# A change to a kernel

A Trainium2 kernel in raw Bass. Each change is traced through the code before it is run; then its result is given, and at the end why.

## The inputs

The reference program's inputs, by name, type and shape:

~~~text
x: float32 [6250, 256]
src: int32 [106250]
dst: int32 [106250]
L0_gnn_W_l: float32 [256, 256]
L0_gnn_W_r: float32 [256, 256]
L0_gnn_att: float32 [4, 64]
L0_gnn_bias: float32 [256]
L0_gnn_W1: float32 [256, 256]
L0_gnn_b1: float32 [256]
L0_gnn_W2: float32 [256, 256]
L0_gnn_b2: float32 [256]
L0_gnn_gamma1: float32 [256]
L0_gnn_beta1: float32 [256]
L0_gnn_gamma2: float32 [256]
L0_gnn_beta2: float32 [256]
L0_ffn_Wg: float32 [256, 8]
L0_ffn_bg: float32 [8]
L0_ffn_W1: float32 [8, 256, 512]
L0_ffn_b1: float32 [8, 512]
L0_ffn_W2: float32 [8, 512, 256]
L0_ffn_b2: float32 [8, 256]
~~~

## The kernel

This version passes the check below. Parts that the changes do not touch are left out, as marked.

~~~python
import itertools
from contextlib import ExitStack
import concourse.bass as bass
import numpy as np
from concourse import mybir
F32 = mybir.dt.float32
BF16 = mybir.dt.bfloat16
F32R = mybir.dt.float32r
I32 = mybir.dt.int32
U32 = mybir.dt.uint32
ALU = mybir.AluOpType
ACT = mybir.ActivationFunctionType
AX = mybir.AxisListType
P = 128
N = 6250
D = 256
DH = D // P
H = 4
C = D // H
# ... lines 20 to 30 left out
T = 32
NU = T // 2
# ... lines 33 to 46 left out
XC = C + 2
XW = H * XC
PARTS = 2
# ... lines 50 to 58 left out
BATCH = 2 * P
# ... lines 60 to 79 left out
def tiles(engine, n, front, unroll, body, start=0):
# ... lines 81 to 90 left out
def wait_past(engine, semaphore, value):
    if isinstance(value, int) and value <= 0:
        return
    engine.wait_ge(semaphore, value)
# ... lines 95 to 99 left out
def heads_of(row):
    return row.rearrange("p (h w) -> p h w", w=XC)
def in_heads(row):
    return row.rearrange("p (h c) -> p h c", c=C)
def prepare_edges(nc, k):
    with ExitStack() as ctx:
        sb = lambda name, shape, dt=F32: ctx.enter_context(nc.sbuf_tensor(name, shape, dt))
        sem = lambda name: ctx.enter_context(nc.semaphore(name))
# ... lines 108 to 110 left out
        turn_ps = ctx.enter_context(nc.psum_tensor("p_turn_ps", [P, 512], F32))
# ... lines 112 to 117 left out
        odd = sb("p_odd", [P, P])
# ... lines 119 to 141 left out
        last = sb("p_last", [NCH, T + 2])
        go_on = sb("p_go_on", [NCH, T + 1])
        single = sb("p_single", [NCH, T + 1])
        fresh = sb("p_fresh", [NCH, H, T])
        gates = sb("p_gates", [NCH, GATES], BF16)
        blank = sb("p_blank", [1, 2])
        w_att = sb("w_att", [P, DH, D])
# ... lines 149 to 152 left out
        rel_ready, src_ready, turned, ends_turned = sem("p_rel_s"), sem("p_src_s"), sem("p_turned"), sem("p_ends_turned")
# ... lines 154 to 156 left out
        with nc.Block(no_gpsimd_drain=True) as block:
# ... lines 158 to 199 left out
            def _(act):
# ... lines 201 to 205 left out
                act.dma_start(k.att_all[:, :], k.att.rearrange("h c -> (h c)").partition_broadcast(P)).then_inc(k.w_in, 16)
                for a, w in enumerate((k.W_l, k.W_r)):
                    for h in range(DH):
                        act.dma_start(heads_of(k.w_ext[:, a, h, :])[:, :, 0:C],
                                      w[h * P:(h + 1) * P].rearrange("p (n c) -> p n c", c=C)).then_inc(k.w_in, 16)
# ... lines 211 to 215 left out
                for a, b in ((0, NT // 2), (NT // 2, NT)):
                    nc.scalar.copy(k.acc[:, a:b, :], k.iota_row[:, 0:1][:, :, None].to_broadcast([P, b - a, XW]))
# ... lines 218 to 220 left out
            def _(pool):
# ... lines 222 to 229 left out
                for a, rows in enumerate((k.dst_tab, k.src_tab)):
                    pool.sem_inc(k.taken, 1)
# ... lines 232 to 236 left out
            def _(dve):
# ... lines 238 to 247 left out
                link(nc.vector.tensor_scalar(k.ident[:, :], k.iota_row[:, :], k.iota_col[:, 0:1], None, ALU.is_equal))
# ... lines 249 to 251 left out
                dve.wait_ge(turned, 1)
                link(nc.vector.tensor_copy(cols[:, :], turn_ps[:, 0:2 * P:P]))
                nc.vector.tensor_copy(odd[:, :], turn_ps[:, P:2 * P]).then_inc(patterned, 1)
# ... lines 255 to 257 left out
                nc.vector.tensor_tensor(below[:, :, :], edge[:, None, :].to_broadcast([P, Q, NT - 1]),
                                        last_f[:, :, None].to_broadcast([P, Q, NT - 1]), ALU.is_gt).then_inc(patterned, 1)
# ... lines 260 to 264 left out
                link(nc.vector.tensor_tensor(past[:, :, :], unit[:, :, None].to_broadcast(shape),
                                             starts[:, None, :].to_broadcast(shape), ALU.is_ge))
# ... lines 267 to 275 left out
                for h in range(DH):
                    half = heads_of(k.w_ext[:, 0, h, :])
                    link(nc.vector.scalar_tensor_tensor(w_att[:, h, :].rearrange("p (h c) -> p h c", c=C), half[:, :, 0:C], SLOPE,
                                                        k.att_all[:, :].rearrange("p (h c) -> p h c", c=C), ALU.mult, ALU.mult))
                    link(nc.vector.tensor_reduce(half[:, :, C], w_att[:, h, :].rearrange("p (h c) -> p h c", c=C), AX.X, ALU.add))
                    link(nc.vector.tensor_scalar(half[:, :, C + 1], half[:, :, C], -1.0, None, ALU.mult))
                    link(nc.vector.memset(heads_of(k.w_ext[:, 1, h, :])[:, :, C:XC], 0.0))
                att = heads_of(k.att_ext[:, :])
                nc.vector.tensor_scalar(k.att_cols[:, :], k.att_all[:, :], 1.0 - SLOPE, None, ALU.mult)
                nc.vector.memset(att[:, :, C:C + 1], 1.0)
                nc.vector.memset(att[:, :, C + 1:XC], -1.0)
                nc.vector.tensor_scalar(att[:, :, 0:C], k.att_all[:, :].rearrange("p (h c) -> p h c", c=C), 1.0 - SLOPE, None,
# ... lines 288 to 299 left out
                nc.vector.tensor_tensor(rel[:, :, :], slot_f[:, 0], blk_at[:, :, None].to_broadcast([P, SG, P]),
# ... lines 301 to 314 left out
                link(nc.vector.tensor_tensor(rise[:, :, 1:NU], rise[:, :, 1:NU],
                                             rise_bit[:, None, 1:NU].to_broadcast([SG, P // 2 // NU, NU - 1]), ALU.mult))
# ... lines 317 to 321 left out
                for g in range(2):
                    n = min(4, SG - 4 * g)
                    at = slice(4 * g * P, (4 * g + n) * P)
                    dve.wait_ge(turned, 2 + g)
                    nc.vector.tensor_scalar(k.neg_rel[:, at], rel_ps[:, g, 0:n * P], -1.0, None, ALU.mult)
                for g in range(2):
                    n = min(4, SG - 4 * g)
                    at = slice(4 * g * P, (4 * g + n) * P)
                    dve.wait_ge(turned, 4 + g)
# ... lines 331 to 335 left out
                for h in range(H):
# ... lines 337 to 349 left out
                dve.wait_ge(turned, 6)
                nc.vector.tensor_copy(k.fresh[:, :], fresh_ps[:, 0:NCH])
            @block.tensor
            def _(pe):
                pe.wait_ge(patterned, 1)
                for i in range(2):
                    last = nc.tensor.transpose(turn_ps[:, i * P:(i + 1) * P], pattern[:, i, :], k.ident[:, :])
                last.then_inc(turned, 1)
                pe.wait_ge(patterned, COMPARED)
                nc.tensor.matmul(count_ps[:, 0:Q * (NT - 1)], odd[:, :], below[:, :, :].rearrange("p q b -> p (q b)"),
                                 start=True, stop=True).then_inc(counted, 1)
                pe.wait_ge(ends_ready, 1)
                for i, column in enumerate((ends[:, 0], ends[:, 1], blk[:, :])):
                    last = nc.tensor.transpose(ends_ps[:, i * P:(i + 1) * P], column, k.ident[:, :])
                last.then_inc(ends_turned, 1)
                for out, rows, ready in ((rel_ps, rel[:, :, :], rel_ready), (src_ps, slot_f[:, 1], src_ready)):
                    pe.wait_ge(ready, 1)
                    for g in range(2):
                        for q in range(4 * g, min(4 * g + 4, SG)):
                            last = nc.tensor.transpose(out[:, g, (q % 4) * P:(q % 4 + 1) * P], rows[:, q, :], k.ident[:, :])
                        last.then_inc(turned, 1)
                pe.wait_ge(words_then_gates, 2)
                nc.tensor.matmul(fresh_ps[:, 0:NCH], fresh[:, :, :].rearrange("c h t -> c (h t)"), k.ident[0:NCH, 0:NCH],
                                 start=True, stop=True).then_inc(turned, 1)
# ... lines 374 to 378 left out
def norm_scale(nc, link, st, mean, rstd, tmp, root):
    half = D // 2
# ... lines 381 to 384 left out
    link(nc.vector.scalar_tensor_tensor(tmp[:, 0, :], tmp[:, 1, :], 0.5 / half, tmp[:, 0, :], ALU.mult, ALU.add))
# ... lines 386 to 395 left out
def project_nodes(nc, k):
# ... lines 397 to 400 left out
    with ExitStack() as ctx:
        sb = lambda name, shape, dt=F32: ctx.enter_context(nc.sbuf_tensor(name, shape, dt))
        pb = lambda name, shape: ctx.enter_context(nc.psum_tensor(name, shape, F32))
        sem = lambda name: ctx.enter_context(nc.semaphore(name))
        x_all, w_ext, mean, rstd, tmp = k.x_all, k.w_ext, k.ln_mean, k.ln_rstd, k.ln_tmp
        z_sb = sb("z_sb", [P, RING, D])
        zt_sb = sb("zt_sb", [P, 2, 2, P])
        xl_sb = sb("xl_sb", [P, ROWS, XW])
        xr_sb = sb("xr_sb", [P, ROWS, XW])
        parts = sb("xr_parts", [P, ROWS, PARTS, D])
        f_sb = sb("f_sb", [P, 2, XW])
        g_sb = sb("g_sb", [P, 2, XW])
        zt_ps = pb("zt_ps", [P, 2, 512])
        xl_ps = pb("xl_ps", [P, 2, 512])
        xr_ps = pb("xr_ps", [P, 2, 512])
# ... lines 416 to 420 left out
        with nc.Block(no_gpsimd_drain=True) as block:
            @block.sync
            def _(sp):
# ... lines 424 to 430 left out
                for h in range(H):
# ... lines 432 to 434 left out
                sp.wait_ge(k.fixed, 16 * (2 + 2 * H))
# ... lines 436 to 445 left out
            def _(dve):
# ... lines 447 to 465 left out
                def low_part(t, s):
                    dve.wait_ge(high_ready, t + 1)
                    values = heads_of(xr_sb[:, s, :])[:, :, 0:C]
                    nc.vector.tensor_tensor(in_heads(parts[:, s, 1, :]).bitcast(F32R), values, in_heads(parts[:, s, 0, :]),
# ... lines 470 to 489 left out
            def _(act):
                def take_zt(t, s):
# ... lines 492 to 494 left out
                    nc.scalar.copy(zt_sb[:, s % 2], zt_ps[:, s % 2, 0:D].rearrange("p (h n) -> p h n", h=2)).then_inc(zt_taken, 1)
                    act.dma_start(k.z_rows[bass.ds(t * P, P), :], z_sb[:, s]).then_inc(z_kept[s], 16)
                def take_x(t, s):
# ... lines 498 to 500 left out
                    nc.scalar.copy(xl_sb[:, s, :], xl_ps[:, s % 2, 0:XW]).then_inc(x_ready, 1)
                    nc.scalar.copy(xr_sb[:, s, :], xr_ps[:, s % 2, 0:XW]).then_inc(x_ready, 1)
                    if not isinstance(t, int) or t >= 1:
                        high_part(t - 1, (s - 1) % ROWS)
                def high_part(t, s):
                    act.wait_ge(x_ready, 2 * t + 2)
                    nc.scalar.copy(in_heads(parts[:, s, 0, :]).bitcast(F32R), heads_of(xr_sb[:, s, :])[:, :, 0:C]).then_inc(high_ready, 1)
# ... lines 508 to 519 left out
            def _(pe):
                def turn(t, s):
                    pe.wait_ge(z_ready, t + 1)
                    wait_past(pe, zt_taken, t - 1)
                    for h in range(2):
                        last = nc.tensor.transpose(zt_ps[:, s % 2, h * P:(h + 1) * P], z_sb[:, s, h * P:(h + 1) * P],
                                                   k.ident[:, :])
                    last.then_inc(zt_done, 1)
                def project(t, s):
                    pe.wait_ge(zt_taken, t + 1)
                    wait_past(pe, x_ready, 2 * t - 2)
                    for a, out in enumerate((xl_ps, xr_ps)):
                        for h in range(2):
                            last = nc.tensor.matmul(out[:, s, 0:XW], zt_sb[:, s, h, :], w_ext[:, a, h, :],
                                                    start=(h == 0), stop=(h == 1))
                    last.then_inc(mm_done, 1)
                turn(0, 0)
                def both(t, s):
                    turn(t + 1, (s + 1) % RING)
# ... lines 539 to 541 left out
def pack_blocks(nc, k, link, rows, bits, bit):
# ... lines 543 to 550 left out
    link(nc.vector.tensor_tensor(bits[:, :, 1:NU], bits[:, :, 1:NU], bit[:, None, 1:NU].to_broadcast([1, NCH + 2, NU - 1]),
# ... lines 552 to 563 left out
def attend(nc, k):
    QT = 4
    QUADS = T // QT
    RING = 2 * NU
    LEAD = 5
    MSG = 22
    XR = 8
# ... lines 571 to 580 stand in the diff
        sem = lambda name: ctx.enter_context(nc.semaphore(name))
        xl_e = k.ring
        idx = sb("a_idx", [P, 2, T], I32)
        xr_w = sb("a_xr_w", [P, XR, PARTS, D])
        rel_bc = sb("a_rel_bc", [P, 2, 2, QT, P], BF16)
        far_n = sb("a_far_n", [P, QT, P])
        far_e = sb("a_far_e", [P, QT, P])
        hot_n = sb("a_hot_n", [P, 2, QT, P], F32R)
        hot_e = sb("a_hot_e", [P, 2, QT, P])
        pos = sb("a_pos", [P, 2, 2, D])
        lg = sb("a_lg", [P, H, T])
        linear = sb("a_linear", [P, H, T])
# ... lines 593 to 601 left out
        expo = sb("a_expo", [P, 2, P])
# ... lines 603 to 608 left out
        fade = sb("a_fade", [P, 1])
        faded = sb("a_faded", [P, H + 1])
        lane = sb("a_lane", [P, H + 1])
        off_lane = sb("a_off_lane", [P, H + 1])
        spot = sb("a_spot", [P, 2, P])
# ... lines 614 to 623 stand in the diff
                                                                         sem("a_far_e_s"), sem("a_hot_e_s"))
        landed = [sem(f"a_landed{q}") for q in range(LANDS)]
        xr_in = [sem(f"a_xr_in{q}") for q in range(XR)]
        rel_in = [sem(f"a_rel_in{q}") for q in range(2)]
        gate_in = sem("a_gate_in")
        f_done, settled, lg_ready = sem("a_f_s"), sem("a_settled"), sem("a_lg_s")
        rows_done, soft, expo_ready, faded_ready = sem("a_rows"), sem("a_soft"), sem("a_expo_s"), sem("a_faded_s")
        spot_ready, linear_ready = sem("a_spot_s"), sem("a_linear_s")
        turned, exs_ready, msg_ready, sum_done, added = (sem("a_turned"), sem("a_exs_s"), sem("a_msg_s"), sem("a_sum_s"),
# ... lines 633 to 661 left out
        with nc.Block(no_gpsimd_drain=True) as block:
            @block.gpsimd
            def _(pool):
                def gather(c, p, h):
# ... lines 666 to 671 left out
                    pool.sem_inc(k.taken, 1)
# ... lines 673 to 686 left out
            def _(sp):
                def loads(c, p):
# ... lines 689 to 691 left out
                    for j in range(QUADS):
                        row_of = [nc.sync.compute_val(blocks[2 * j + g]) for g in range(2)]
                        for g in range(2):
# ... lines 695 to 697 left out
                            sp.dma_start(xr_w[:, h % XR].rearrange("p a w -> p (a w)"), rows.rearrange("o p w -> (o p) w")).then_inc(xr_in[h % XR], 16)
# ... lines 699 to 705 left out
            def _(act):
                def indices(c, half):
                    nc.scalar.copy(idx[:, half, :], k.src_e[:, bass.ds(c * T, T)]).then_inc(idx_ready, 1)
# ... lines 709 to 722 left out
                def hot_nodes(c, j):
                    act.wait_ge(far_n_ready, c * QUADS + (j + 1))
                    wait_past(act, f_done, c * NU + 2 * (j - 1))
                    nc.scalar.activation(hot_n[:, j % 2], far_n[:, :, :], ACT.Relu, scale=-1.0,
                                         bias=k.one[:, 0:1]).then_inc(hot_n_ready, 1)
                def near_edges(c, j):
                    wait_past(act, hot_e_ready, c * QUADS + j)
                    if j == 0:
                        nc.scalar.copy(near_rel[:, :], k.neg_rel[:, bass.ds(c * T, T)]).then_inc(far_e_ready, 1)
# ... lines 732 to 735 left out
                def hot_edges(c, j):
                    act.wait_ge(far_e_ready, c * (T + 1) + ((j + 1) * QT + 1))
                    wait_past(act, sum_done, c * NU + 2 * (j - 1))
                    nc.scalar.activation(hot_e[:, j % 2], far_e[:, :, :], ACT.Relu, scale=-1.0,
                                         bias=k.one[:, 0:1]).then_inc(hot_e_ready, 1)
                def linear_parts(c, half):
                    act.wait_ge(f_done, c * NU)
                    wait_past(act, rows_done, c - 1)
                    act.sem_inc(k.taken, 1)
                    nc.scalar.copy(linear[:, :, :], half.rearrange("p t (h w) -> p h t w", w=XC)[:, :, :, C]).then_inc(linear_ready, 1)
# ... lines 746 to 749 left out
                    act.wait_ge(sides_ready, 3 * c - 1)
                    nc.scalar.activation(side[:, :, :], side[:, :, :], ACT.Copy, scale=-NEG).then_inc(sides_ready, 1)
                def exponents(c):
                    act.wait_ge(soft, (c - 1) * SOFT + 12)
                    nc.scalar.activation(expo[:, 0], below_peak[:, :], ACT.Exp).then_inc(expo_ready, 1)
# ... lines 755 to 766 stand in the diff
                        other, ring = (c + 1) % 2, xl_e[:, (c + 1) % 2 * T:(c + 1) % 2 * T + T, :]
                    else:
                        other = ring_half(mybir.EngineType.Activation, c)[1]
                        ring = xl_e.rearrange("p (s t) w -> p s t w", s=2)[:, bass.ds(other, 1)].rearrange("p o t w -> p (o t) w")
                        other = bass.ds(other, 1)
                    for j in range(QUADS):
                        last = j + 1 == QUADS
                        quad = (c + last, (j + 1) % QUADS) if has_logits(c + last) else None
                        edges = behind(c, 2 * j + 3, SUM)
                        if edges:
                            edges = edges[0], edges[2] // 2
                        if quad:
                            near_nodes(*quad)
                            hot_nodes(*quad)
# ... lines 781 to 783 left out
                                    relative_rows(*ahead)
                        if soft_in and j == 0:
                            linear_parts(c, ring)
                            side_masks(c)
                        if soft_in and j == 3:
                            exponents(c)
# ... lines 790 to 797 stand in the diff
                            gates_of(c)
                        if j == 4 and has_logits(c + 1):
                            if not isinstance(c, int) or c > 0:
                                act.wait_ge(f_done, c * NU)
                            target = idx[:, other, :]
                            nc.scalar.copy(target if isinstance(c, int) else target.rearrange("p o t -> p (o t)"),
# ... lines 804 to 811 left out
            def _(dve):
                def make_masks():
# ... lines 814 to 819 left out
                    nc.vector.memset(off_lane[:, H:H + 1], -NEG)
                    nc.vector.tensor_scalar(lane[:, H:H + 1], k.iota_row[:, 0:1], k.iota_col[:, 0:1], None, ALU.is_equal)
                    nc.vector.tensor_scalar(lane[:, 0:H], k.iota_row[:, 0:P:T], k.iota_col[:, 0:1], None, ALU.is_equal).then_inc(masks, 1)
                def make_cut_back():
                    dve.wait_ge(masks, 1)
                    nc.vector.tensor_scalar(off_lane[:, 0:H], lane[:, 0:H], 1.0, NEG, ALU.subtract, ALU.mult)
                    nc.vector.tensor_copy(cut_back[:, :, 1:P], cut[:, :, P - 1:0:-1]).then_inc(masks, 1)
# ... lines 827 to 833 stand in the diff
                        dve.wait_ge(added, sums[0] * NU + (sums[2] + 1))
                    else:
                        dve.wait_ge(settled, c * NU + (h + 1))
                    if h == 0:
                        wait_past(dve, rows_done, c)
# ... lines 839 to 849 stand in the diff
                    if alone:
                        wait_past(dve, added, n)
                    if hh == 0:
                        softmax(cc, 3, block)
# ... lines 854 to 860 stand in the diff
                        ins.then_inc(soft, 1)
                    def after(i):
                        wait_past(dve, soft, did + i)
                    g_in, g_pass, b_in, b_pass = gate_views(gate[:, :])
                    cut_c = cut[:, bass.ds(cc, 1), :].rearrange("p o e -> p (o e)")
                    from_before, from_behind = reach_t[:, 0, T - 1:T], reach_t[:, 1, 0:1]
                    if part == 0:
                        wait_past(dve, turned, cc)
                        node = ends[:, 0, bass.ds(cc, 1)]
                        nc.vector.tensor_scalar(spot[:, 0], k.iota_row[:, :], node, None, ALU.is_equal).then_inc(spot_ready, 1)
                        nc.vector.tensor_scalar(spot[:, 1], k.iota_row[:, :], node, None, ALU.not_equal).then_inc(spot_ready, 1)
                        dve.wait_ge(rows_done, cc + 1)
                        done(1, nc.vector.tensor_tensor_scan(run[:, :], cut_c, lgr_ps, -NEG, ALU.add, ALU.max))
                        after(1)
                        dve.wait_ge(masks, 2)
                        done(2, nc.vector.tensor_tensor_scan(top[:, ::-1], cut_back[:, bass.ds(cc, 1), :].rearrange("p o e -> p (o e)"), run[:, ::-1], -NEG, ALU.add,
                                                             ALU.max))
                    if part == 1:
                        after(2)
                        done(3, nc.vector.transpose(edge_t[:, :, :], top[:, :].rearrange("p (b t) -> p b t", t=T)[:, 0:P // T:P // T - 1]))
                        dve.wait_ge(gate_in, cc * 16 + 16)
# ... lines 882 to 892 left out
                    if part == 2:
                        dve.wait_ge(sides_ready, 3 * cc + 3)
# ... lines 895 to 899 left out
                        done(12, nc.vector.tensor_tensor(below_peak[:, :], lgr_ps, peak[:, :], ALU.subtract))
                        done(13, nc.vector.scalar_tensor_tensor(expo[:, 1], cut_c, -1.0 / NEG, peak[:, :], ALU.mult, ALU.mult))
                        done(14, nc.vector.tensor_tensor(fade[:, :], from_before, peak[:, 0:1], ALU.subtract))
                    if part == 3:
                        dve.wait_ge(turned, cc + 1)
                        at = k.acc[:, bass.ds(block, 1), :].rearrange("p o (h w) -> p (o h) w", w=XC)
                        done(15, nc.vector.tensor_tensor(at[:, :, 0:C + 1], at[:, :, 0:C + 1],
                                                         fade_ps[:, 0:H, None].to_broadcast([P, H, C + 1]), ALU.mult))
                        done(16, nc.vector.tensor_scalar(at[:, :, C + 1], at[:, :, C + 1], fade_ps[:, H:H + 1], None, ALU.mult))
                def step(c):
                    first = isinstance(c, int) and c == 0
                    if not first:
                        word = nc.values_load_multi_w_load_instructions(k.words[:, bass.ds(c, 1)], engines=[mybir.EngineType.DVE],
                                                                        min_val=0, max_val=2 * WORD_HALF - 1)[1][0]
                        blocks = blocks_of(word)
                    if isinstance(c, int):
                        halves = [xl_e[:, (c + b) % 2 * T:(c + b) % 2 * T + T, :] for b in range(2)]
                    else:
                        odd = word // WORD_HALF
                        halves = [xl_e.rearrange("p (s t) w -> p s t w", s=2)[:, bass.ds(s, 1)].rearrange("p o t w -> p (o t) w")
                                  for s in (odd, (odd + 1) & 1)]
                    for h in range(NU):
                        sums = behind(c, h, SUM)
                        if has_logits(c):
                            settle(c, h)
                        if sums:
                            add_up(sums[0], sums[2], blocks[h], not has_logits(c))
                        msgs = behind(c, h, MSG)
                        if msgs:
                            messages(msgs[0], halves[msgs[1] % 2], msgs[2])
                        if has_logits(c):
                            logits_of(c, h, sums)
                        if softmax_in(c) and 1 <= h <= 3:
                            softmax(c - 1, h - 1)
                        if first and h == 2:
                            make_masks()
                        if first and h == 4:
                            make_cut_back()
# ... lines 938 to 940 left out
            @block.tensor
            def _(pe):
                def logits_of(c, p, h):
                    j, g = h // 2, h % 2
                    if g == 0:
# ... lines 946 to 978 stand in the diff
                    pe.wait_ge(spot_ready, 2 * cc + 2)
                    nc.tensor.matmul(fade_ps, spot[:, 0], faded[:, :], start=True, stop=False)
                    nc.tensor.matmul(fade_ps, spot[:, 1], lane[:, :], start=False, stop=True)
                    for a in range(2):
                        last = nc.tensor.transpose(turn_ps[:, a * P:(a + 1) * P], expo[:, a], k.ident[:, :])
                    last.then_inc(turned, 1)
                def step(c, p):
                    for h in range(NU):
                        if has_logits(c):
                            logits_of(c, p, h)
                        if softmax_in(c) and h == 1:
                            turn_logits(c - 1)
                        if softmax_in(c) and h == 6:
                            turn_weights(c - 1)
                        sums = behind(c, h, SUM)
                        if sums:
                            sums_of(sums[0], (p + sums[1]) % 2, sums[2])
                steps(pe, step)
def batch_scale(nc, link, stats, par, scale, tmp, root):
    for h in range(DH):
        link(nc.vector.bn_aggr(tmp[:, h, 0:2], stats[:, h]))
    link(nc.vector.tensor_copy(tmp[:, :, 2], tmp[:, :, 1]))
# ... lines 1001 to 1005 left out
def join_heads(nc, k):
    B = 2
    STEPS = (NT + B - 1) // B
    RING = 4
    with ExitStack() as ctx:
        sb = lambda name, shape, dt=F32: ctx.enter_context(nc.sbuf_tensor(name, shape, dt))
        pb = lambda name, shape: ctx.enter_context(nc.psum_tensor(name, shape, F32))
        sem = lambda name: ctx.enter_context(nc.semaphore(name))
        par = sb("j_par", [P, 2, DH])
        bias = sb("j_bias", [P, DH])
        over = sb("j_over", [P, NT, H])
        share = sb("j_share", [P, NT, H])
        peak = sb("j_peak", [P, NT, H])
        tops = sb("j_tops", [P, 2, NT, H])
        xl = sb("j_xl", [P, RING, B, XW])
        z = sb("j_z", [P, RING, B, D])
        own = sb("j_own", [P, 2, B, D])
        mean = sb("j_mean", [P, 2, B, D])
        stats = sb("j_stats", [P, DH, STEPS, 6])
        tmp = sb("j_tmp", [P, DH, 4])
        turn_ps = pb("j_turn_ps", [P, 2, DH, B * P])
# ... lines 1027 to 1030 left out
        even_ready, odd_ready, scaled, turned, kept, did = (sem("j_even_s"), sem("j_odd_s"), sem("j_scaled"), sem("j_turned"),
                                                            sem("j_kept"), sem("j_did"))
        heads = lambda a: a.rearrange("p u (h c) -> p u h c", c=C)
        tiles_in = lambda i: min(B, NT - i * B)
        with nc.Block(no_gpsimd_drain=True) as block:
            @block.sync
            def _(sp):
                def load(i, s):
                    wait_past(sp, turned, i - (RING - 1))
# ... lines 1040 to 1056 left out
            def _(dve):
                link = link_on(dve, k)
                acc = k.acc[:, :, :].rearrange("p b (h w) -> p b h w", w=XC)
                spent, own_logit = acc[:, :, :, C], k.own[:, 0:NT, :]
                link(nc.vector.tensor_scalar(peak[:, :, :], spent, 0.5, 1.0, ALU.is_gt, ALU.subtract))
                link(nc.vector.scalar_tensor_tensor(tops[:, 0], peak[:, :, :], NEG, acc[:, :, :, C + 1], ALU.mult, ALU.add))
# ... lines 1063 to 1071 left out
                def scale(i):
                    n, s = tiles_in(i), i % 2
                    rows = acc[:, i * B:i * B + n, :, 0:C]
                    wait_past(dve, turned, i - 1)
                    nc.vector.tensor_tensor(heads(mean[:, s, 0:n]), rows,
                                            over[:, i * B:i * B + n, :][:, :, :, None].to_broadcast([P, n, H, C]),
                                            ALU.mult).then_inc(scaled, 1)
                def odd_messages(i):
# ... lines 1080 to 1082 left out
                    for h in range(H):
                        at = slice(h * C, (h + 1) * C)
                        nc.vector.scalar_tensor_tensor(own[:, i % 2, 1, at], xl[:, s, 1, h * XC:h * XC + C], share[:, t, h:h + 1],
# ... lines 1086 to 1105 left out
            def _(act):
# ... lines 1107 to 1109 left out
                def even_messages(i):
                    s, t = i % RING, i * B
                    act.wait_ge(xl_in[s], i // RING * 16 + 16)
                    wait_past(act, turned, i - 1)
                    for h in range(H):
                        nc.scalar.activation(own[:, i % 2, 0, h * C:(h + 1) * C], xl[:, s, 0, h * XC:h * XC + C], ACT.Copy,
                                             scale=share[:, t, h:h + 1]).then_inc(even_ready, 1)
                def keep(i):
                    n = tiles_in(i) * P
                    act.wait_ge(turned, i + 1)
                    for h in range(DH):
                        nc.scalar.activation(k.feat[:, h, i * (B * P):i * (B * P) + n], turn_ps[:, i % 2, h, 0:n], ACT.Identity,
# ... lines 1122 to 1130 left out
            def _(pe):
                def turn(i):
# ... lines 1133 to 1136 left out
                    for u in range(tiles_in(i)):
                        if u == 0:
                            pe.wait_ge(even_ready, H * (i + 1))
                            parts = (z[:, s, 0], mean[:, b, 0], own[:, b, 0])
                        else:
                            pe.wait_ge(odd_ready, H * (i + 1))
                            parts = (mean[:, b, 1], own[:, b, 1])
                        for h in range(DH):
                            for n, part in enumerate(parts):
                                last = nc.tensor.matmul(turn_ps[:, b, h, u * P:(u + 1) * P], part[:, h * P:(h + 1) * P], k.ident[:, :],
                                                        start=(n == 0), stop=(n + 1 == len(parts)))
                    last.then_inc(turned, 1)
                for i in range(STEPS):
                    turn(i)
def feed_forward(nc, k):
    with ExitStack() as ctx:
        sb = lambda name, shape, dt=F32: ctx.enter_context(nc.sbuf_tensor(name, shape, dt))
        pb = lambda name, shape: ctx.enter_context(nc.psum_tensor(name, shape, F32))
        sem = lambda name: ctx.enter_context(nc.semaphore(name))
# ... lines 1156 to 1159 left out
        up_ps = pb("f_up_ps", [P, 2, 2, 256])
        down_ps = pb("f_down_ps", [P, 2, 2, 256])
# ... lines 1162 to 1239 left out
def route_tokens(nc, k):
    G = max(GROUPS)
    LAST = len(GROUPS) - 1
    FIRST = [sum(GROUPS[:g]) for g in range(len(GROUPS) + 1)]
# ... lines 1244 to 1248 left out
    with ExitStack() as ctx:
        sb = lambda name, shape, dt=F32: ctx.enter_context(nc.sbuf_tensor(name, shape, dt))
        pb = lambda name, shape: ctx.enter_context(nc.psum_tensor(name, shape, F32))
        sem = lambda name: ctx.enter_context(nc.semaphore(name))
        pad = k.spare[:, 0:2 * ZW].rearrange("p (u w) -> p u w", u=2)
        z = sb("r_z", [P, NT, ZW])
        at = [2 * ZW]
# ... lines 1256 to 1281 left out
        before = sb("r_before", [P, E, G])
# ... lines 1283 to 1297 left out
        odd = sb("r_odd", [1, E])
# ... lines 1299 to 1305 left out
        y_ps = pb("r_y_ps", [P, Y_RING, 512])
        zt_ps = pb("r_zt_ps", [P, 2, 512])
        score_ps = pb("r_score_ps", [P, 2, 512])
        rank_ps = pb("r_rank_ps", [P, 2, 256])
# ... lines 1310 to 1315 left out
        with nc.Block(no_gpsimd_drain=True) as block:
            @block.sync
            def _(sp):
# ... lines 1319 to 1339 left out
                for u in range(2):
                    sp.dma_start(k.out[N + u * P:N + (u + 1) * P, :], pad[:, u, 0:D]).then_inc(pads_stored, 16)
# ... lines 1342 to 1344 left out
            def _(act):
# ... lines 1346 to 1351 left out
                def take(t):
# ... lines 1353 to 1355 left out
                    nc.scalar.copy(zt[:, t % 2, :, 0:n],
# ... lines 1357 to 1360 left out
                def normalise(t):
                    n, g = tokens(t), max(g for g in range(len(GROUPS)) if FIRST[g] <= t)
                    act.wait_ge(scaled, g + 1)
                    nc.scalar.activation(z[0:n, t, 0:D], k.x1[0:n, t, :], ACT.Identity, scale=rstd[0:n, t:t + 1],
# ... lines 1365 to 1385 left out
            def _(pe):
                def turn_y(t):
# ... lines 1388 to 1390 left out
                    for h in range(DH):
                        last = nc.tensor.transpose(y_ps[0:n, t % Y_RING, h * P:(h + 1) * P], y[:, t % Y_RING, h, 0:n], k.ident[:, :])
                    last.then_inc(y_turned, 1)
                def turn_z(t):
# ... lines 1395 to 1397 left out
                    for h in range(DH):
                        last = nc.tensor.transpose(zt_ps[:, t % 2, h * P:h * P + n], z[0:n, t, h * P:(h + 1) * P], k.ident[0:n, 0:n])
# ... lines 1400 to 1441 left out
            def _(dve):
# ... lines 1443 to 1454 left out
                link(nc.vector.tensor_copy(z[:, :, D:ZW], ids_i[:, :, None]))
                dve.wait_ge(w_in, before_route + 32)
                nc.vector.tensor_copy(bg_all[:, :, :], bg[:, None, :].to_broadcast([1, G, E])).then_inc(biased, 1)
                dve.wait_ge(k.x1_in, 32)
                def add(t):
                    n = tokens(t)
                    dve.wait_ge(y_turned, t + 1)
                    nc.vector.tensor_tensor(k.x1[0:n, t, :], y_ps[0:n, t % Y_RING, 0:D], k.x1[0:n, t, :], ALU.add).then_inc(summed, 1)
# ... lines 1463 to 1476 left out
                def spread(g):
                    at, half = slice(FIRST[g], FIRST[g + 1]), D // 2
# ... lines 1479 to 1634 left out
            def _(pool):
                nc.gpsimd.iota(ids_i[:, :], [[P, NT]], base=0, channel_multiplier=1).then_inc(iotas, 1)
                for g in range(len(GROUPS)):
                    pool.wait_ge(rows_ready, g + 1)
                    pool.sem_inc(k.taken, 1)
# ... lines 1640 to 1645 left out
def apply_experts(nc, k):
    RING = 4
    with ExitStack() as ctx:
        pb = lambda name, shape: ctx.enter_context(nc.psum_tensor(name, shape, F32))
        sb = lambda name, shape, dt=F32: ctx.enter_context(nc.sbuf_tensor(name, shape, dt))
        sem = lambda name: ctx.enter_context(nc.semaphore(name))
# ... lines 1652 to 1682 left out
        with nc.Block(no_gpsimd_drain=True) as block:
# ... lines 1684 to 1711 left out
            def _(pool):
                def store(s, q):
# ... lines 1714 to 1716 left out
                    pool.sem_inc(k.taken, 1)
                    for u in range(2):
                        if u and mixed(s):
                            pool.wait_ge(stored[q], 16)
                            pool.sem_inc(k.taken, 1)
# ... lines 1722 to 1727 left out
            def _(pe):
# ... lines 1729 to 1768 left out
                nc.tensor.transpose(y_ps[:, 0, 0, 0:E * HC], k.be1_rows[:, :],
                                    k.ident[0:E * HC, 0:E * HC]).then_inc(bias_turned, 1)
# ... lines 1771 to 1787 left out
            def _(act):
                def take_zt(s, q):
                    act.wait_ge(z_turned, s + 1)
                    wait_past(act, up_done, 2 * s - 2)
                    nc.scalar.copy(zt[:, q % 2], zt_ps[:, q % 2]).then_inc(zt_ready, 1)
                def gelu(s, q):
                    if mixed(s):
                        halves = [(slice(u * P, (u + 1) * P), e) for u, e in enumerate(experts_of_halves(mybir.EngineType.Activation, s))]
                    else:
                        halves = [(slice(0, BATCH), experts_of(mybir.EngineType.Activation, s, 1)[0])]
# ... lines 1798 to 1806 left out
                nc.scalar.copy(be1[:, :, :], y_ps[:, 0, 0, 0:E * HC].rearrange("p (e j) -> p e j", e=E)).then_inc(bias_ready, 1)
# ... lines 1808 to 1818 left out
            def _(dve):
                def bias_down(s, q):
                    if mixed(s):
                        halves = [(slice(u, u + 1), e) for u, e in enumerate(experts_of_halves(mybir.EngineType.DVE, s))]
                    else:
                        halves = [(slice(0, 2), experts_of(mybir.EngineType.DVE, s, 1)[0])]
# ... lines 1825 to 1837 left out
def graph_ffn_kernel(nc, *args):
# ... lines 1839 to 1857 left out
    with ExitStack() as ctx:
# ... lines 1859 to 1861 left out
        k.ident = keep("ident", [P, P])
# ... lines 1863 to 1865 left out
        k.halves = keep("halves", [1, 2, 2 * MIXED], I32)
        k.acc = keep("acc", [P, NT, XW])
        k.own = keep("own", [P, NTP, H])
        k.ring = keep("ring", [P, 2 * T, XW])
        k.chain, k.linked = ctx.enter_context(nc.semaphore("chain")), 0
        k.var_ready, k.root_ready, k.asked, k.given = (ctx.enter_context(nc.semaphore("var_ready")),
                                                       ctx.enter_context(nc.semaphore("root_ready")), 0, 0)
        ring = k.ring[:, :, :].rearrange("p t w -> p (t w)")
# ... lines 1874 to 1881 left out
        k.taken = ctx.enter_context(nc.semaphore("taken"))
# ... lines 1883 to 1938 left out
~~~

## The check

Each version is built for the chip and then run in the instruction-level simulator with its race detector on. The run must end, and the outputs must be finite and agree with the reference within bounds. A version can fail by a data race, a semaphore race, a deadlock, NaN or inf, wrong values, a read of memory that it has not written, or a refusal by the build. The simulator fills memory that was never written with NaN and refuses most reads of bytes that still belong to an earlier tile. The race detector takes semaphore waits and drains, with what follows from them, as order. Queue order serves between TensorE's matmuls and transposes, except in the row-tile case below; on another engine it does not order a compute instruction's write after an earlier compute instruction's read, whatever the distance. It also counts as data races, when nothing orders them, two engines on one PSUM bank and 32-partition quadrant, reads included; two matmuls from different row tiles of one tiling mode into one bank and quadrant; and two Pool instructions in which different Q7 cores both read or both write the same 16 partitions, the cores being counted from each operand's start partition. A wait on an engine's compute instruction covers its earlier compute instructions. Most reads of SBUF or PSUM bytes last written under another tensor's name are refused, padding included.

## Change 1, to the kernel above

~~~diff
--- before.py
+++ after.py
@@ -571,10 +571,9 @@
     AHEAD = 6
     LANDS = 8
     SOFT = 16
-    FS = 4
     assert NCH % 2 == 1 and NU % LANDS == 0 and T == 32 and NU == 16
-    o_slot = lambda h: 1 if h == NU - 1 else h % 3
-    o_freed_by = lambda h: h - (4, 2, 4)[h] if h < 3 else h - 2 if h == NU - 1 else h - 3
+    slot = lambda h: 1 if h == NU - 1 else h % 3
+    freed_by = lambda h: h - (4, 2, 4)[h] if h < 3 else h - 2 if h == NU - 1 else h - 3
     with ExitStack() as ctx:
         sb = lambda name, shape, dt=F32: ctx.enter_context(nc.sbuf_tensor(name, shape, dt))
         pb = lambda name, shape: ctx.enter_context(nc.psum_tensor(name, shape, F32))
@@ -614,10 +613,12 @@
         rows = sb("a_rows_f", [1, NCH + 2, NU])
         bits = sb("a_bits", [1, NCH + 2, NU])
         bit = sb("a_bit", [1, NU])
-        f_ps = pb("a_f_ps", [P, FS, 2, D])
+        f_ps = pb("a_f_ps", [P, 3, 2, D])
         o_ps = pb("a_o_ps", [P, 3, 512])
         sm_ps = pb("a_sm_ps", [P, 512])
-        lgr_ps, turn_ps, fade_ps = sm_ps[:, 0:P], sm_ps[:, P:3 * P], sm_ps[:, 3 * P:3 * P + H + 1]
+        lgr_ps, fade_ps = sm_ps[:, 0:P], sm_ps[:, P:P + H + 1]
+        turn_ps = pb("a_turn_ps", [P, 512])
+        exs_of = turn_ps[:, 0:P].rearrange("p (h t) -> p t h", t=T)
         masks = sem("a_masks")
         sides_ready = sem("a_sides_s")
         idx_ready, far_n_ready, hot_n_ready, far_e_ready, hot_e_ready = (sem("a_idx_s"), sem("a_far_n_s"), sem("a_hot_n_s"),
@@ -755,12 +756,6 @@
                 def fade_factor(c):
                     act.wait_ge(soft, (c - 1) * SOFT + 14)
                     nc.scalar.activation(faded[:, :], off_lane[:, :], ACT.Exp, bias=fade[:, 0:1]).then_inc(faded_ready, 1)
-                def weights(c, half):
-                    act.wait_ge(turned, c)
-                    act.sem_inc(k.taken, 1)
-                    out = half.rearrange("p t (h w) -> p t h w", w=XC)[:, :, :, C:XC]
-                    nc.scalar.copy(out.rearrange("p t h a -> p a h t"),
-                                   turn_ps.rearrange("p (a h t) -> p a h t", a=2, t=T)).then_inc(exs_ready, 1)
                 def step(c):
                     soft_in = softmax_in(c)
                     if isinstance(c, int):
@@ -790,8 +785,6 @@
                             fade_factor(c)
                         if edges:
                             near_edges(*edges)
-                        if soft_in and j == 3:
-                            weights(c, ring)
                         if edges:
                             hot_edges(*edges)
                         if has_logits(c) and j == 3:
@@ -827,7 +820,7 @@
                 att = k.att_cols[:, None, :].to_broadcast([P, 2, D])
                 def settle(c, h):
                     dve.wait_ge(f_done, c * NU + (h + 1))
-                    nc.vector.scalar_tensor_tensor(pos[:, h % 2], f_ps[:, h % FS], 0.0, att, ALU.max,
+                    nc.vector.scalar_tensor_tensor(pos[:, h % 2], f_ps[:, slot(h)], 0.0, att, ALU.max,
                                                    ALU.mult).then_inc(settled, 1)
                 def logits_of(c, h, sums):
                     if sums:
@@ -839,11 +832,17 @@
                     nc.vector.tensor_reduce(lg[:, :, 2 * h:2 * h + 2].rearrange("p h t -> p t h"),
                                             pos[:, h % 2].rearrange("p t (h c) -> p t h c", c=C), AX.X,
                                             ALU.add).then_inc(lg_ready, 1)
+                def weights(cc, half):
+                    dve.wait_ge(turned, cc + 1)
+                    out = half.rearrange("p t (h w) -> p t h w", w=XC)[:, :, :, C:XC]
+                    nc.vector.tensor_copy(out.rearrange("p t h a -> p a h t"),
+                                          turn_ps[:, 0:2 * P].rearrange("p (a h t) -> p a h t", a=2, t=T)).then_inc(exs_ready, 1)
                 def messages(cc, half, hh):
                     if hh == 0:
-                        dve.wait_ge(exs_ready, cc + 1)
+                        weights(cc, half)
                     at = half[:, 2 * hh:2 * hh + 2, :].rearrange("p t (h w) -> p t h w", w=XC)
-                    nc.vector.tensor_tensor(at[:, :, :, 0:C], at[:, :, :, 0:C], at[:, :, :, C:C + 1].to_broadcast([P, 2, H, C]),
+                    nc.vector.tensor_tensor(at[:, :, :, 0:C], at[:, :, :, 0:C],
+                                            exs_of[:, 2 * hh:2 * hh + 2, :, None].to_broadcast([P, 2, H, C]),
                                             ALU.mult).then_inc(msg_ready, 1)
                 def add_up(cc, hh, block, alone):
                     n = cc * NU + hh
@@ -854,7 +853,7 @@
                         dve.wait_ge(soft, (cc + 1) * SOFT)
                     dve.wait_ge(sum_done, n + 1)
                     at = k.acc[:, bass.ds(block, 1), :].rearrange("p o w -> p (o w)")
-                    nc.vector.tensor_tensor(at, o_ps[:, o_slot(hh), 0:XW], at, ALU.add).then_inc(added, 1)
+                    nc.vector.tensor_tensor(at, o_ps[:, slot(hh), 0:XW], at, ALU.add).then_inc(added, 1)
                 def softmax(cc, part, block=None):
                     did = cc * SOFT
                     def done(i, ins):
@@ -946,33 +945,35 @@
                         pe.wait_ge(hot_n_ready, c * QUADS + (j + 1))
                     pe.wait_ge(xr_in[h % XR], c * (16 * NU // XR) + (h // XR + 1) * 16)
                     pe.wait_ge(landed[h % LANDS], c * (32 * NU // LANDS) + (h // LANDS + 1) * 32)
-                    wait_past(pe, settled, c * NU + (h - FS + 1))
+                    wait_past(pe, settled, c * NU + (freed_by(h) + 1))
                     for u in range(2):
                         for a in range(PARTS):
-                            nc.tensor.matmul(f_ps[:, h % FS, u, :], hot_n[:, j % 2, 2 * g + u, :], xr_w[:, h % XR, a, :].bitcast(F32R),
+                            nc.tensor.matmul(f_ps[:, slot(h), u, :], hot_n[:, j % 2, 2 * g + u, :], xr_w[:, h % XR, a, :].bitcast(F32R),
                                              start=(a == 0), stop=False)
-                        last = nc.tensor.matmul(in_heads(f_ps[:, h % FS, u, :]), k.ident[:, :],
+                        last = nc.tensor.matmul(in_heads(f_ps[:, slot(h), u, :]), k.ident[:, :],
                                                 heads_of(xl_e[:, p * T + 2 * h + u, :])[:, :, 0:C], start=False, stop=True)
                     last.then_inc(f_done, 1)
                 def sums_of(cc, pp, hh):
                     j, g = hh // 2, hh % 2
                     if g == 0:
                         pe.wait_ge(hot_e_ready, cc * QUADS + (j + 1))
+                    if hh == 0:
+                        pe.wait_ge(exs_ready, cc + 1)
                     pe.wait_ge(msg_ready, cc * NU + (hh + 1))
-                    wait_past(pe, added, cc * NU + (o_freed_by(hh) + 1))
+                    wait_past(pe, added, cc * NU + (freed_by(hh) + 1))
                     for u in range(2):
-                        last = nc.tensor.matmul(o_ps[:, o_slot(hh), 0:XW], hot_e[:, j % 2, 2 * g + u, :],
+                        last = nc.tensor.matmul(o_ps[:, slot(hh), 0:XW], hot_e[:, j % 2, 2 * g + u, :],
                                                 xl_e[:, pp * T + 2 * hh + u, :], start=(u == 0), stop=(u == 1))
                     last.then_inc(sum_done, 1)
                 def turn_logits(cc):
                     pe.wait_ge(lg_ready, (cc + 1) * NU)
-                    wait_past(pe, exs_ready, cc)
                     wait_past(pe, soft, cc * SOFT)
                     pe.wait_ge(linear_ready, cc + 1)
                     nc.tensor.matmul(lgr_ps, lg[:, :, :].rearrange("p h t -> p (h t)"), k.ident[:, :], start=True, stop=False)
                     nc.tensor.matmul(lgr_ps, linear[:, :, :].rearrange("p h t -> p (h t)"), k.ident[:, :], start=False, stop=True).then_inc(rows_done, 1)
                 def turn_weights(cc):
                     pe.wait_ge(masks, 1)
+                    wait_past(pe, msg_ready, cc * NU)
                     pe.wait_ge(soft, cc * SOFT + 14)
                     pe.wait_ge(expo_ready, cc + 1)
                     pe.wait_ge(faded_ready, cc + 1)
~~~

### Trace

1. Hunks in order:
- `FS` goes; `o_slot`/`o_freed_by` become `slot`/`freed_by`.
- `f_ps` shrinks from 4 banks to 3. `sm_ps` keeps logits and fade, with `fade_ps` moved to columns 128..132. `turn_ps` gets a tensor of its own (512 fp32), and `exs_of` is a view of its first 128 columns.
- ACT loses `weights`: its `turned` wait, a `taken` increment, the copy and the `exs_ready` increment.
- The ACT call at `j == 3` goes.
- `settle` indexes `slot(h)`.
- DVE gains `weights`, called from `messages` at `hh == 0`; `messages` takes its factor from PSUM through `exs_of`.
- `add_up` is only renamed.
- PE: the `settled` wait uses `freed_by`; `sums_of` gains an `exs_ready` wait; `turn_logits` loses one; `turn_weights` gains a `msg_ready` wait.

2. PSUM space. Before: f 4 banks, o 3, sm 1, which is 8. After: f 3 (each slot 2*256*4 = 2048 bytes), o 3, sm 1, turn 1, again 8. The total fits exactly as before.

3. Ring of three for f. The slots for h = 0..15 are 0,1,2,...,12→0, 13→1, 14→2, 15→1.
- h=3 waits for `settled` 1, from h=0, slot 0.
- h=15 waits for c*16+14, from h=13, slot 1.
- In the next step h=0 has -4, the previous 12 (slot 0); h=1 has -1, the previous 15 (slot 1); h=2 has -2, the previous 14 (slot 2).

At c=0 the values for h=0..2 are -3, -1, -1, which `wait_past` skips. Every reuse therefore names the last user of that bank. `settle` is the only printed f reader, and its increment rides on the reading instruction, so there is no bank collision.

4. Can the shorter ring deadlock? The tightest case is h=15, which needs `settle(c,13)`. DVE must first finish step 12, whose `add_up` waits for sums that PE issues by its own step 12. Likewise PE (c,1) needs `settle(c-1,15)`, and DVE step 14 needs nothing from PE beyond step 14. PE h=5 needs `settle(c,2)`, after softmax part 0 on DVE, which needs `rows_done` from PE's h=1. No cycle appears.

5. Timing of the new `turn_weights` wait. The body of `behind` is left out; the calls fit a lag in h units, so MSG = 22 puts message 0 of cc=c-1 at DVE (c,6) and message 15 of c-2 at (c,5). PE at (c,6) waits for `msg_ready` >= (c-1)*16, which is met by DVE step 5. That step needs `f_done` (c,5) and the sums of PE step 5, both earlier on PE. For cc=0 the value is 0 and is skipped. PE then turns and increments `turned` to c. DVE at (c,6) does `settle`, then possibly `add_up`, whose sums PE issues after the turn, then `weights` waiting for `turned >= cc + 1`. PE's sums in that step use an older chunk, so PE does not wait for DVE's step 6. The order is consistent.

6. Do `expo_ready` and `faded_ready` still arrive? ACT at `j == 3` runs `hot_nodes(c,4)`, which needs `f_done` c*16+6, satisfied by PE's h=5, then `exponents` and `fade_factor`. PE's turn at h=6 follows. Removing the ACT wait on `turned` only frees ACT.

7. The waits lost with ACT's copy. ACT rewrites `expo[:, 0]` and `faded` in the next step; PE read them in the transposes and the fade matmul. Was `wait_ge(turned, c)` the only order? `exponents(c+1)` waits for `soft` c*16+12, incremented by DVE after its `weights` wait on `turned` >= c at step c. The chain PE → DVE → ACT closes it, and for `faded` likewise through c*16+14. `gates_of` is left out, but ACT still waits for `soft` 14 in `fade_factor` just before, after the part-1 gate reads. The lost `taken` increment has no printed waiter.

8. `turn_logits` without `exs_ready`. That wait kept PE off the `sm_ps` bank while ACT read `turn_ps` there. ACT no longer reads it; DVE's reads of `lgr_ps` and `fade_ps` end at `soft` 16, and `wait_past(pe, soft, cc * SOFT)` remains. The fade matmul inside `turn_weights` follows `soft` 14, beyond the last `lgr_ps` read at 12; parts 15 and 16 wait for `turned`.

9. The `turn_ps` bank. Writers: the two transposes, which fill columns 0..255. Readers: `weights` (0..255) and all sixteen `messages` (0..127), all on DVE. The first read follows `turned`; the next overwrite follows sixteen `msg_ready` increments, and those come after `weights` in DVE's order, so a wait on them covers its read too. Neither unwritten bytes nor a collision can be met.

10. Values of `exs_of`. The transpose of `expo[:, 0]` gives columns (h t). ACT's old copy placed a=0 at column C of token t, head h, precisely what `messages` used to read. `exs_of` as `p t h` with `[2*hh:2*hh+2, :]` yields the same number, fp32, uncast.

11. Ring columns C:XC, now written by DVE.
- ACT's `linear_parts` reads column C first: `linear_ready` → PE's `turn_logits` → `turned` → `weights`. Ordered.
- `messages` touches only 0:C, disjoint from `weights`, so no wait between them on DVE is needed and the stale read the Trainium skill describes for VectorE without a semaphore does not arise: nothing reads C:XC on DVE any more.
- PE reads full rows of XW; `pe.wait_ge(exs_ready, cc + 1)` at `hh == 0` covers these, and PE's order carries it to later hh.
- A later gather into the half has its waits left out; sums follow `weights` and `messages`, so any wait on `sum_done` covers the new writer.

12. Legality. The Trainium skill's PSUM page allows a VectorE instruction one PSUM tensor input: `messages` has `at` in SBUF and `exs_of` in PSUM. Free dims of `exs_of` are (t 2, step 1), (h 4, step 32), (c 64, step 0): three that do not merge, and the two-tensor layout has 3-D patterns, the partition being carried apart. `weights` copies with out steps 1, 66, 264, three dims, the shape ACT used. `half` on DVE comes from DVE's own `word`. Starts are at partition 0.

13. Semaphore counts. `exs_ready` still rises once per chunk, by one engine, in order. The tail with no logits runs the same turn, weights and sums, `settle` being absent on both sides.

14. Weighing. No fault was found. The riskiest new access is the long-lived read of `turn_ps` by `messages` against the next chunk's transposes; `wait_past(pe, msg_ready, cc * NU)` closes it. What remains uncertain is the unseen gather code and stray uses of removed names. The forecast is that the version passes.

Verdict before the run: it passes the check (chance of passing: 87 in 100).

### Result

The version passed the check. It also gave the right result on a Trainium2 chip.

## Why change 1 passed

A near version failed with a data race:

~~~text
PsumBankConflict: PSUM bank conflict (core 0): Activation READ(a_sm_ps) and the earlier DVE READ(a_sm_ps) both use PSUM bank 7, partitions 0-31, and nothing orders them: the earlier instruction is DVE instruction #441 and engine Activation is only synchronized with DVE instructions through #435.
Prior Instruction I-4573 : DVE TensorTensor wait:S[a_turned]>=1 out=[dt.float32@ring_set:[[16896, 128], [66, 8], [1, 64]]] in=[dt.float32@ring_set:[[16896, 128], [66, 8], [1, 64]], dt.float32@a_sm_ps_set:[[512, 128], [1, 2], [32, 4], [0, 64]]] op=AluOpType.mult  update:S[a_msg_s]++1
[cut]
~~~

From that version to this one (the hunks that bear on the fault; 7 others are left out):

~~~diff
--- before.py
+++ after.py
@@ -615,9 +614,10 @@
         bits = sb("a_bits", [1, NCH + 2, NU])
         bit = sb("a_bit", [1, NU])
-        f_ps = pb("a_f_ps", [P, FS, 2, D])
+        f_ps = pb("a_f_ps", [P, 3, 2, D])
         o_ps = pb("a_o_ps", [P, 3, 512])
         sm_ps = pb("a_sm_ps", [P, 512])
-        turn_ps = sm_ps[:, :].rearrange("p (s n) -> p s n", s=2)
-        lgr_ps, fade_ps = o_ps[:, 0, 512 - P:512], o_ps[:, 1, 512 - P:512 - P + H + 1]
+        lgr_ps, fade_ps = sm_ps[:, 0:P], sm_ps[:, P:P + H + 1]
+        turn_ps = pb("a_turn_ps", [P, 512])
+        exs_of = turn_ps[:, 0:P].rearrange("p (h t) -> p t h", t=T)
         masks = sem("a_masks")
         sides_ready = sem("a_sides_s")
@@ -757,20 +757,12 @@
                     act.wait_ge(soft, (c - 1) * SOFT + 14)
                     nc.scalar.activation(faded[:, :], off_lane[:, :], ACT.Exp, bias=fade[:, 0:1]).then_inc(faded_ready, 1)
-                def weights(c, half, turn):
-                    act.wait_ge(turned, c)
-                    act.sem_inc(k.taken, 1)
-                    out = half.rearrange("p t (h w) -> p t h w", w=XC)[:, :, :, C:XC]
-                    nc.scalar.copy(out.rearrange("p t h a -> p a h t"),
-                                   turn.rearrange("p (a h t) -> p a h t", a=2, t=T)).then_inc(exs_ready, 1)
                 def step(c):
                     soft_in = softmax_in(c)
                     if isinstance(c, int):
                         other, ring = (c + 1) % 2, xl_e[:, (c + 1) % 2 * T:(c + 1) % 2 * T + T, :]
-                        turn = turn_ps[:, other]
                     else:
                         other = ring_half(mybir.EngineType.Activation, c)[1]
                         ring = xl_e.rearrange("p (s t) w -> p s t w", s=2)[:, bass.ds(other, 1)].rearrange("p o t w -> p (o t) w")
                         other = bass.ds(other, 1)
-                        turn = turn_ps[:, other].rearrange("p o n -> p (o n)")
                     for j in range(QUADS):
                         last = j + 1 == QUADS
@@ -794,6 +786,4 @@
                         if edges:
                             near_edges(*edges)
-                        if soft_in and j == 3:
-                            weights(c, ring, turn)
                         if edges:
                             hot_edges(*edges)
@@ -843,10 +833,15 @@
                                             pos[:, h % 2].rearrange("p t (h c) -> p t h c", c=C), AX.X,
                                             ALU.add).then_inc(lg_ready, 1)
-                def messages(cc, half, turn, hh):
+                def weights(cc, half):
+                    dve.wait_ge(turned, cc + 1)
+                    out = half.rearrange("p t (h w) -> p t h w", w=XC)[:, :, :, C:XC]
+                    nc.vector.tensor_copy(out.rearrange("p t h a -> p a h t"),
+                                          turn_ps[:, 0:2 * P].rearrange("p (a h t) -> p a h t", a=2, t=T)).then_inc(exs_ready, 1)
+                def messages(cc, half, hh):
                     if hh == 0:
-                        dve.wait_ge(turned, cc + 1)
+                        weights(cc, half)
                     at = half[:, 2 * hh:2 * hh + 2, :].rearrange("p t (h w) -> p t h w", w=XC)
-                    expo_of = turn[:, 0:P].rearrange("p (h t) -> p t h", t=T)[:, 2 * hh:2 * hh + 2]
-                    nc.vector.tensor_tensor(at[:, :, :, 0:C], at[:, :, :, 0:C], expo_of[:, :, :, None].to_broadcast([P, 2, H, C]),
+                    nc.vector.tensor_tensor(at[:, :, :, 0:C], at[:, :, :, 0:C],
+                                            exs_of[:, 2 * hh:2 * hh + 2, :, None].to_broadcast([P, 2, H, C]),
                                             ALU.mult).then_inc(msg_ready, 1)
                 def add_up(cc, hh, block, alone):
@@ -968,19 +961,18 @@
                         pe.wait_ge(exs_ready, cc + 1)
                     pe.wait_ge(msg_ready, cc * NU + (hh + 1))
-                    wait_past(pe, added, cc * NU + (o_freed_by(hh) + 1))
+                    wait_past(pe, added, cc * NU + (freed_by(hh) + 1))
                     for u in range(2):
-                        last = nc.tensor.matmul(o_ps[:, o_slot(hh), 0:XW], hot_e[:, j % 2, 2 * g + u, :],
+                        last = nc.tensor.matmul(o_ps[:, slot(hh), 0:XW], hot_e[:, j % 2, 2 * g + u, :],
                                                 xl_e[:, pp * T + 2 * hh + u, :], start=(u == 0), stop=(u == 1))
                     last.then_inc(sum_done, 1)
                 def turn_logits(cc):
                     pe.wait_ge(lg_ready, (cc + 1) * NU)
-                    wait_past(pe, exs_ready, cc)
                     wait_past(pe, soft, cc * SOFT)
                     pe.wait_ge(linear_ready, cc + 1)
                     nc.tensor.matmul(lgr_ps, lg[:, :, :].rearrange("p h t -> p (h t)"), k.ident[:, :], start=True, stop=False)
                     nc.tensor.matmul(lgr_ps, linear[:, :, :].rearrange("p h t -> p (h t)"), k.ident[:, :], start=False, stop=True).then_inc(rows_done, 1)
-                def turn_weights(cc, half):
+                def turn_weights(cc):
                     pe.wait_ge(masks, 1)
-                    wait_past(pe, msg_ready, cc * NU - NU)
+                    wait_past(pe, msg_ready, cc * NU)
                     pe.wait_ge(soft, cc * SOFT + 14)
                     pe.wait_ge(expo_ready, cc + 1)
@@ -990,5 +982,5 @@
                     nc.tensor.matmul(fade_ps, spot[:, 1], lane[:, :], start=False, stop=True)
                     for a in range(2):
-                        last = nc.tensor.transpose(turn_ps[:, half, a * P:(a + 1) * P], expo[:, a], k.ident[:, :])
+                        last = nc.tensor.transpose(turn_ps[:, a * P:(a + 1) * P], expo[:, a], k.ident[:, :])
                     last.then_inc(turned, 1)
                 def step(c, p):
~~~

The easiest break is two engines on the `turn_ps` bank. `messages` now reads `exs_of` from PSUM sixteen times per chunk instead of the ring's column. The new `weights` stands on the same engine, DVE, behind `dve.wait_ge(turned, cc + 1)`, so no second engine reads that bank. The only writers are TensorE's two transposes, held by `wait_past(pe, msg_ready, cc * NU)`: with one buffer, all sixteen readers of the chunk before, and the `weights` copy ahead of them, must be done. `turn_ps` also has a bank apart from `lgr_ps` and `fade_ps`.

The near version shows what the move prevents. There ACT kept `weights(c, ring, turn)`, and `messages` waited only on `turned`. The message's earlier access is a DVE multiply reading `a_sm_ps` with `wait:S[a_turned]>=1`, which is `messages`. The Activation instruction is cut off; the only printed ACT read of that bank is the copy in `weights`. Both follow the same `turned` and nothing orders them. Reads count: the check and the Trainium skill's PSUM page both treat two engines reading one bank and quadrant together as a collision.

In the starting kernel ACT's copy also read that bank, but `messages` waited on `exs_ready` and took its factor from the ring.

The trace in hindsight. The forecast was right. Step 9 decided it: every reader of `turn_ps` is DVE, and sixteen `msg_ready` increments precede the next overwrite. Step 3 is false in "-3, -1, -1": `freed_by(1)` is -1, so the waits are for -3, 0, -1; all are still skipped. Step 12 is false for integer c in "comes from DVE's own `word`": those halves come from `(c + b) % 2`. Steps 4 and 5 rested on the unseen `SUM` and `behind`, step 7 on unseen gate reads, step 11 on the unseen gather waits. The pass closes those doubts for the simulated run, and the chip gave the right result too. The trace named no fault.

To carry over. When a VectorE instruction starts reading its operand straight from a PSUM bank, list every other engine that reads or writes that bank after the same semaphore, reads against reads included. With a single buffer, check that the next writer waits for the last reader of the previous round.
